# A change to a kernel

A Trainium2 kernel in Tile. Each change is traced through the code before it is run; then its result is given, and at the end why.

## The inputs

From the reference program:

~~~python
kernel_name = 'mk_seq_postln_d1_jaxref_r8_f17f9a'
_drawn_inputs = setup_inputs
def setup_inputs(seed: int=0):
    np.random.seed(seed)
    _w = jnp.asarray
    def _L0_attn_setup():
        import jax, jax.numpy as jnp
        import numpy as np
        H, KV, HD, HID = (32, 8, 128, 512)
        THETA, FACTOR, HI_FF, LO_FF, ORIG_MAX = (500000.0, 8.0, 4.0, 1.0, 1024)
        def _llama3_inv_freq():
            inv = 1.0 / THETA ** (np.arange(0, HD, 2, dtype=np.float64) / HD)
            wavelen = 2.0 * np.pi / inv
            low_wl = ORIG_MAX / LO_FF
            high_wl = ORIG_MAX / HI_FF
            smooth = (ORIG_MAX / wavelen - LO_FF) / (HI_FF - LO_FF)
            scaled = np.where(wavelen > low_wl, inv / FACTOR, inv)
            mid = (wavelen <= low_wl) & (wavelen >= high_wl)
            scaled = np.where(mid, (1 - smooth) * inv / FACTOR + smooth * inv, scaled)
            return scaled.astype(np.float32)
        def _rope_cos_sin(T):
            inv = _llama3_inv_freq()
            pos = np.arange(T, dtype=np.float32)
            freqs = pos[:, None] * inv[None, :]
            emb = np.concatenate([freqs, freqs], axis=-1)
            return (jnp.asarray(np.cos(emb)), jnp.asarray(np.sin(emb)))
        def _rotate_half(x):
            x1, x2 = jnp.split(x, 2, axis=-1)
            return jnp.concatenate([-x2, x1], axis=-1)
        key = jax.random.key(seed)
        ks = jax.random.split(key, 5)
        s = 1.0 / np.sqrt(HID)
        return {'x': jax.random.normal(ks[0], (1, 256, HID), jnp.float32), 'wq': jax.random.normal(ks[1], (HID, H * HD), jnp.float32) * s, 'wk': jax.random.normal(ks[2], (HID, KV * HD), jnp.float32) * s, 'wv': jax.random.normal(ks[3], (HID, KV * HD), jnp.float32) * s, 'wo': jax.random.normal(ks[4], (H * HD, HID), jnp.float32) * s}
    _L0_attn_in = _L0_attn_setup()
    def _L0_ffn_setup():
        import jax, jax.numpy as jnp
        import numpy as np
        RMS_EPS = 1e-05
        key = jax.random.key(seed)
        k1, k2, k3, k4 = jax.random.split(key, 4)
        B, S, H, I = (1, 256, 512, 1792)
        x = jax.random.normal(k1, (B, S, H), dtype=jnp.float32)
        ln_w = jnp.ones((H,), dtype=jnp.float32)
        gate_w = jax.random.normal(k2, (I, H), dtype=jnp.float32) * 0.02
        up_w = jax.random.normal(k3, (I, H), dtype=jnp.float32) * 0.02
        down_w = jax.random.normal(k4, (H, I), dtype=jnp.float32) * 0.02
        return {'x': x, 'ln_w': ln_w, 'gate_w': gate_w, 'up_w': up_w, 'down_w': down_w}
    _L0_ffn_in = _L0_ffn_setup()
    _d = {'L0_attn_x': _L0_attn_in['x'], 'L0_attn_wq': _L0_attn_in['wq'], 'L0_attn_wk': _L0_attn_in['wk'], 'L0_attn_wv': _L0_attn_in['wv'], 'L0_attn_wo': _L0_attn_in['wo'], 'L0_ffn_ln_w': _L0_ffn_in['ln_w'], 'L0_ffn_gate_w': _L0_ffn_in['gate_w'], 'L0_ffn_up_w': _L0_ffn_in['up_w'], 'L0_ffn_down_w': _L0_ffn_in['down_w']}
    _x0 = _d['L0_attn_x']
    _d['L0_attn_x'] = jax.random.normal(jax.random.fold_in(jax.random.key(seed), 1), (1, 1024, 512), dtype=_x0.dtype)
    del _x0
    return _d
def setup_inputs(seed=0):
    import zlib
    import numpy as np
    out = dict(_drawn_inputs(seed))
    spreads = {'L0_ffn_ln_w': (1.0, 0.2)}
    factors = {}
    for name, (base, spread) in spreads.items():
        noise = np.random.default_rng([zlib.crc32(name.encode()), seed]).standard_normal(out[name].shape)
        drawn = base * np.exp(spread * noise) if base else spread * noise
        out[name] = jnp.asarray(drawn.astype(out[name].dtype))
    for name, factor in factors.items():
        out[name] = (out[name] * factor).astype(out[name].dtype)
    return out
~~~

## The kernel

This version passes the check below.

~~~python
import math
from contextlib import ExitStack
import concourse.bass as bass
import concourse.tile as tile
from concourse import mybir
from concourse._compat import with_exitstack
from concourse.masks import make_identity
F32 = mybir.dt.float32
AF = mybir.ActivationFunctionType
ALU = mybir.AluOpType
AX = mybir.AxisListType
PSUM = bass.MemoryType.PSUM
P = 128
T = 1024
HID = 512
HEADS = 32
KV = 8
HD = 128
REP = HEADS // KV
INNER = 1792
NT = T // P
NC = HID // P
NI = INNER // P
W = 512
Q = 32
B = P // Q
EPS = 1e-5
MASKED = -3.0e38
@with_exitstack
def kernel_body(
    ctx: ExitStack,
    tc: tile.TileContext,
    x: bass.AP,
    wq: bass.AP,
    wk: bass.AP,
    wv: bass.AP,
    wo: bass.AP,
    ln_w: bass.AP,
    gate_t: bass.AP,
    up_t: bass.AP,
    down_t: bass.AP,
    rope_cos: bass.AP,
    rope_sin: bass.AP,
    out: bass.AP,
):
    nc = tc.nc
    scale = 1.0 / math.sqrt(HD)
    const = ctx.enter_context(tc.tile_pool(name="const", bufs=1))
    keep = ctx.enter_context(tc.tile_pool(name="keep", bufs=1))
    wp = ctx.enter_context(tc.tile_pool(name="wp", bufs=4))
    small = ctx.enter_context(tc.tile_pool(name="small", bufs=8))
    ps_s = ctx.enter_context(tc.tile_pool(name="ps_s", bufs=2, space=PSUM))
    ps_m = ctx.enter_context(tc.tile_pool(name="ps_m", bufs=4, space=PSUM))
    def pair(name):
        return ps_s.tile([P, 2 * W], F32, tag="pair", name=name)
    def mbank(name):
        return ps_m.tile([P, W], F32, tag="mbank", name=name)
    def stat(tag, name):
        return small.tile([P, 1], F32, tag=tag, name=name)
    def weight(name, src):
        rows, cols = src.shape
        t = wp.tile([P, 4, W], F32, tag="w", name=name)
        nc.sync.dma_start(
            t[:, : rows // P, :cols], src.rearrange("(c p) f -> p c f", p=P)
        )
        return t
    res = [keep.tile([P, HID], F32, tag=f"res{i}", name=f"res{i}") for i in range(NT)]
    for i in range(NT):
        nc.sync.dma_start(res[i], x[i * P : (i + 1) * P, :])
    ident = const.tile([P, P], F32, tag="ident", name="ident")
    make_identity(nc, ident)
    mask = const.tile([P, Q], F32, tag="mask", name="mask")
    nc.gpsimd.memset(mask, 0.0)
    for h in range(REP):
        nc.gpsimd.affine_select(
            mask[h * Q : (h + 1) * Q, :],
            mask[h * Q : (h + 1) * Q, :],
            pattern=[[-1, Q]],
            base=0,
            channel_multiplier=1,
            compare_op=ALU.is_ge,
            fill=MASKED,
        )
    eps = const.tile([P, 1], F32, tag="eps", name="eps")
    nc.gpsimd.memset(eps, EPS)
    lnw = const.tile([P, NC], F32, tag="lnw", name="lnw")
    with ExitStack() as att:
        ap = att.enter_context(tc.tile_pool(name="ap", bufs=1))
        pp = att.enter_context(tc.tile_pool(name="pp", bufs=3))
        xp = att.enter_context(tc.tile_pool(name="xp", bufs=1))
        yp = att.enter_context(tc.tile_pool(name="yp", bufs=3))
        op = att.enter_context(tc.tile_pool(name="op", bufs=2))
        cos = ap.tile([P, T], F32, tag="cos", name="cos")
        sin = ap.tile([P, T], F32, tag="sin", name="sin")
        xT = ap.tile([P, NC, T], F32, tag="xT", name="xT")
        def group_weights(g):
            wk_g = ap.tile([P, NC, HD], F32, tag="wk", name=f"wk{g}")
            nc.sync.dma_start(
                wk_g,
                wk[:, g * HD : (g + 1) * HD].rearrange("(c p) f -> p c f", p=P),
            )
            cols = slice(g * REP * HD, (g + 1) * REP * HD)
            return wk_g, weight(f"wq{g}", wq[:, cols]), weight(f"wo{g}", wo[cols, :])
        wv_h = weight("wv0", wv[:, :W])
        loaded = group_weights(0)
        nc.sync.dma_start(cos, rope_cos)
        nc.sync.dma_start(sin, rope_sin)
        nc.sync.dma_start(lnw, ln_w.rearrange("(c p) -> p c", p=P))
        for i in range(NT):
            pt = mbank(f"xt_ps{i}").rearrange("p (c t) -> p c t", c=NC)
            for c in range(NC):
                nc.tensor.transpose(pt[:, c, :], res[i][:, c * P : (c + 1) * P], ident)
            nc.vector.tensor_copy(xT[:, :, i * P : (i + 1) * P], pt)
        def values(h, w):
            v = ap.tile([P, NT, W], F32, tag="v", name=f"v{h}")
            for j in range(NT):
                pv = mbank(f"v_ps{h}_{j}")
                for c in range(NC):
                    nc.tensor.matmul(
                        pv,
                        lhsT=xT[:, c, j * P : (j + 1) * P],
                        rhs=w[:, c, :],
                        start=(c == 0),
                        stop=(c == NC - 1),
                    )
                nc.scalar.copy(v[:, j, :], pv)
            return v
        def project(dst, w, cols, name):
            for h in range(T // W):
                ts = slice(h * W, (h + 1) * W)
                ps = mbank(f"{name}_ps{h}")
                for c in range(NC):
                    nc.tensor.matmul(
                        ps,
                        lhsT=w[:, c, cols],
                        rhs=xT[:, c, ts],
                        start=(c == 0),
                        stop=(c == NC - 1),
                    )
                a = op.tile([P, W], F32, tag="rope_a", name=f"{name}_a{h}")
                b = op.tile([P, W], F32, tag="rope_b", name=f"{name}_b{h}")
                nc.vector.tensor_tensor(a, ps, cos[:, ts], ALU.mult)
                nc.vector.tensor_tensor(b[:64, :], ps[64:, :], sin[64:, ts], ALU.mult)
                nc.vector.tensor_tensor(b[64:, :], ps[:64, :], sin[:64, ts], ALU.mult)
                nc.gpsimd.tensor_tensor(dst(h, a), dst(h, a, a), dst(h, a, b), ALU.add)
        def keys_at(kT):
            def at(h, _, src=None):
                return kT[:, h * W : (h + 1) * W] if src is None else src
            return at
        def queries_at(qT, head):
            def at(h, _, src=None):
                if src is None:
                    n = W // Q
                    return qT[:, h * n : (h + 1) * n, head, :]
                return src.rearrange("p (n q) -> p n q", q=Q)
            return at
        def scores(g, t, qT, kT, x):
            n = (t + 1) * Q
            u = f"{g}_{t}"
            s = pair(f"s{u}")
            for k0 in range(0, n, W):
                k1 = min(n, k0 + W)
                nc.tensor.matmul(
                    s[:, k0:k1],
                    lhsT=qT[:, t, :, :].rearrange("p h q -> p (h q)"),
                    rhs=kT[:, k0:k1],
                    start=True,
                    stop=True,
                )
            nc.vector.tensor_tensor(s[:, t * Q : n], s[:, t * Q : n], mask, ALU.add)
            nmax = stat("nmax", f"nmax{u}")
            nc.vector.tensor_reduce(nmax, s[:, :n], AX.X, ALU.max, negate=True)
            p = pp.tile([P, T], F32, tag="p", name=f"p{u}")
            total = stat("total", f"total{u}")
            nc.scalar.activation(p[:, :n], s[:, :n], AF.Exp, bias=nmax, accum_out=total)
            share = stat("share", f"share{u}")
            nc.vector.reciprocal(share, total)
            nc.gpsimd.tensor_scalar(
                p[:, :n], p[:, :n], share, 1.0, ALU.mult, ALU.mult
            )
            nc.vector.transpose(
                x[:, : t + 1, t % B, :],
                p[:, :n].rearrange("p (b k) -> p b k", k=Q),
            )
        def gather(g, i, x):
            y = yp.tile([P, NT, REP, P], F32, tag="y", name=f"y{g}_{i}")
            for h in range(REP):
                for b in range(B):
                    nc.sync.dma_start(
                        y[b * Q : (b + 1) * Q, : i + 1, h, :],
                        x[h * Q : (h + 1) * Q, b : B * (i + 1) : B, :, :].rearrange(
                            "p j t q -> p j (t q)"
                        ),
                    )
            return y
        def values_steps(g, i, y):
            u = f"{g}_{i}"
            bank = []
            oT = op.tile([P, REP, P], F32, tag="oT", name=f"oT{u}")
            col = (g % 4) * HD
            def weigh(j):
                if j == 0:
                    bank.append(mbank(f"o{u}"))
                o = bank[0]
                nc.tensor.matmul(
                    o,
                    lhsT=vs[g // 4][:, j, col : col + HD],
                    rhs=y[:, j, :, :].rearrange("p h q -> p (h q)"),
                    start=(j == 0),
                    stop=(j == i),
                )
                if j == i:
                    nc.scalar.copy(oT.rearrange("p h q -> p (h q)"), o)
            return [lambda j=j: weigh(j) for j in range(i + 1)], oT
        def project_out(g, i, oT, wo_g):
            y = mbank(f"y{g}_{i}")
            for h in range(REP):
                nc.tensor.matmul(
                    y,
                    lhsT=oT[:, h, :],
                    rhs=wo_g[:, h, :],
                    start=(h == 0),
                    stop=(h == REP - 1),
                )
            nc.vector.tensor_tensor(res[i], y, res[i], ALU.add)
        vs = {0: values(0, wv_h)}
        steps, after, ready = [], None, None
        for g in range(KV):
            wk_g, wq_g, wo_g = loaded
            nc.gpsimd.tensor_scalar(wk_g, wk_g, scale, 1.0, ALU.mult, ALU.mult)
            kT = ap.tile([P, T], F32, tag="kT", name=f"kT{g}")
            project(keys_at(kT), wk_g, slice(0, HD), f"k{g}")
            qT = ap.tile([P, T // Q, REP, Q], F32, tag="qT", name=f"qT{g}")
            for h in range(REP):
                project(queries_at(qT, h), wq_g, slice(h * HD, (h + 1) * HD), f"q{g}_{h}")
            if g + 1 == KV // 2:
                wv_h = weight("wv1", wv[:, W:])
            if g + 1 < KV:
                loaded = group_weights(g + 1)
            for i in range(NT):
                if g == KV // 2 and i == 1:
                    vs[1] = values(1, wv_h)
                x = xp.tile([P, T // Q, B, Q], F32, tag="x", name=f"x{g}_{i}")
                for b in range(1, B):
                    nc.gpsimd.memset(x[:, i * B + b, :b, :], 0.0)
                for b in range(B):
                    scores(g, i * B + b, qT, kT, x)
                    if b == 0 and ready is not None:
                        project_out(*ready)
                        ready = None
                    if b:
                        for step in steps[
                            (b - 1) * len(steps) // 3 : b * len(steps) // 3
                        ]:
                            step()
                ready = after
                y = gather(g, i, x)
                steps, oT = values_steps(g, i, y)
                after = (g, i, oT, wo_g)
        if ready is not None:
            project_out(*ready)
        for step in steps:
            step()
        project_out(*after)
    with ExitStack() as ffn:
        fp = ffn.enter_context(tc.tile_pool(name="fp", bufs=1))
        gp = ffn.enter_context(tc.tile_pool(name="gp", bufs=3))
        nT = fp.tile([P, NC, T], F32, tag="nT", name="nT")
        hT = fp.tile([P, NI, T], F32, tag="hT", name="hT")
        def statistics(i, name):
            parts = small.tile([P, 6], F32, tag="bn", name=f"{name}_bn{i}")
            nc.vector.bn_stats(parts, res[i])
            mv = small.tile([P, 2], F32, tag="mv", name=f"{name}_mv{i}")
            nc.vector.bn_aggr(mv, parts)
            return mv
        def rstd(var, factor, name):
            r = stat("rstd", name)
            nc.scalar.activation(r, var, AF.Sqrt, bias=eps, scale=factor)
            nc.vector.reciprocal(r, r)
            return r
        for i in range(NT):
            mv = statistics(i, "ln1")
            r = rstd(mv[:, 1:2], 1.0, f"ln1_r{i}")
            nc.vector.tensor_scalar(
                res[i], res[i], mv[:, 0:1], r, ALU.subtract, ALU.mult
            )
            sq = gp.tile([P, HID], F32, tag="sq", name=f"sq{i}")
            total = stat("total", f"sqsum{i}")
            nc.scalar.activation(sq, res[i], AF.Square, accum_out=total)
            r = rstd(total, 1.0 / HID, f"rms_r{i}")
            n = gp.tile([P, HID], F32, tag="n", name=f"n{i}")
            nc.vector.tensor_scalar(n, res[i], r, None, ALU.mult)
            pt = mbank(f"nt_ps{i}").rearrange("p (c t) -> p c t", c=NC)
            for c in range(NC):
                nc.tensor.transpose(pt[:, c, :], n[:, c * P : (c + 1) * P], ident)
            for c in range(NC):
                nc.vector.tensor_scalar(
                    nT[:, c, i * P : (i + 1) * P],
                    pt[:, c, :],
                    lnw[:, c : c + 1],
                    None,
                    ALU.mult,
                )
        for i0 in range(0, INNER, W):
            i1 = min(INNER, i0 + W)
            wg = weight(f"wg{i0}", gate_t[:, i0:i1])
            wu = weight(f"wu{i0}", up_t[:, i0:i1])
            for m in range(i0 // P, i1 // P):
                cols = slice(m * P - i0, (m + 1) * P - i0)
                for h in range(T // W):
                    ts = slice(h * W, (h + 1) * W)
                    gu = pair(f"gu{m}_{h}")
                    for k, w in enumerate((wg, wu)):
                        for c in range(NC):
                            nc.tensor.matmul(
                                gu[:, k * W : (k + 1) * W],
                                lhsT=w[:, c, cols],
                                rhs=nT[:, c, ts],
                                start=(c == 0),
                                stop=(c == NC - 1),
                            )
                    s = gp.tile([P, W], F32, tag="silu", name=f"silu{m}_{h}")
                    nc.scalar.activation(s, gu[:, :W], AF.Silu)
                    nc.vector.tensor_tensor(hT[:, m, ts], gu[:, W:], s, ALU.mult)
        wd = [
            weight(f"wd{i0}", down_t[i0 : min(INNER, i0 + W), :])
            for i0 in range(0, INNER, W)
        ]
        for i in range(NT):
            y = mbank(f"f{i}")
            for m in range(NI):
                nc.tensor.matmul(
                    y,
                    lhsT=hT[:, m, i * P : (i + 1) * P],
                    rhs=wd[m // 4][:, m % 4, :],
                    start=(m == 0),
                    stop=(m == NI - 1),
                )
            nc.vector.tensor_tensor(res[i], y, res[i], ALU.add)
            mv = statistics(i, "ln2")
            r = rstd(mv[:, 1:2], 1.0, f"ln2_r{i}")
            o = gp.tile([P, HID], F32, tag="o", name=f"o{i}")
            nc.vector.tensor_scalar(o, res[i], mv[:, 0:1], r, ALU.subtract, ALU.mult)
            nc.sync.dma_start(out[i * P : (i + 1) * P, :], o)
def _rope_tables():
    import numpy as np
    theta, factor, hi_ff, lo_ff, orig_max = 500000.0, 8.0, 4.0, 1.0, 1024
    inv = 1.0 / theta ** (np.arange(0, HD, 2, dtype=np.float64) / HD)
    wavelen = 2.0 * np.pi / inv
    low_wl = orig_max / lo_ff
    high_wl = orig_max / hi_ff
    smooth = (orig_max / wavelen - lo_ff) / (hi_ff - lo_ff)
    scaled = np.where(wavelen > low_wl, inv / factor, inv)
    mid = (wavelen <= low_wl) & (wavelen >= high_wl)
    scaled = np.where(mid, (1 - smooth) * inv / factor + smooth * inv, scaled)
    freqs = np.arange(T, dtype=np.float32)[:, None] * scaled.astype(np.float32)[None, :]
    cos, sin = np.cos(freqs).T, np.sin(freqs).T
    return (
        np.ascontiguousarray(np.concatenate([cos, cos])),
        np.ascontiguousarray(np.concatenate([sin, -sin])),
    )
def kernel(**inputs):
    import numpy as np
    from concourse import bacc
    from concourse.bass_utils import run_bass_kernel_spmd
    given = {k: np.asarray(a) for k, a in inputs.items()}
    cos, sin = _rope_tables()
    arrays = {
        "x": given["L0_attn_x"].reshape(T, HID),
        "wq": given["L0_attn_wq"],
        "wk": given["L0_attn_wk"],
        "wv": given["L0_attn_wv"],
        "wo": given["L0_attn_wo"],
        "ln_w": given["L0_ffn_ln_w"],
        "gate_t": given["L0_ffn_gate_w"].T,
        "up_t": given["L0_ffn_up_w"].T,
        "down_t": given["L0_ffn_down_w"].T,
        "rope_cos": cos,
        "rope_sin": sin,
    }
    arrays = {k: np.ascontiguousarray(a) for k, a in arrays.items()}
    nc = bacc.Bacc("TRN2", target_bir_lowering=False, num_devices=1)
    args = [
        nc.dram_tensor(k, a.shape, mybir.dt.from_np(a.dtype), kind="ExternalInput").ap()
        for k, a in arrays.items()
    ]
    out = nc.dram_tensor("out", (T, HID), F32, kind="ExternalOutput").ap()
    with tile.TileContext(nc) as tc:
        kernel_body(tc, *args, out)
    r = run_bass_kernel_spmd(nc, [arrays], core_ids=[0])
    return r.results[0]["out"].reshape(1, T, HID)
~~~

## The check

Each version is built for the chip and then run in the instruction-level simulator with its race detector on. The run must end, and the outputs must be finite and agree with the reference within bounds. A version can fail by a data race, a semaphore race, a deadlock, NaN or inf, wrong values, a read of memory that it has not written, or a refusal by the build. The simulator fills memory that was never written with NaN and refuses most reads of bytes that still belong to an earlier tile. Tile gives a tile its slot at its first write; tiles of one tag take their slots in the order in which the code first writes them, while other ready work may be reordered; a deadlock over slots is found when the kernel is built.

## Change 1, to the kernel above

~~~diff
--- before.py
+++ after.py
@@ -24,6 +24,9 @@
 W = 512
 Q = 32
 B = P // Q
+VW = 2 * HD
+LAG = 2
+WB = 3
 EPS = 1e-5
 MASKED = -3.0e38
 @with_exitstack
@@ -47,7 +50,7 @@
     scale = 1.0 / math.sqrt(HD)
     const = ctx.enter_context(tc.tile_pool(name="const", bufs=1))
     keep = ctx.enter_context(tc.tile_pool(name="keep", bufs=1))
-    wp = ctx.enter_context(tc.tile_pool(name="wp", bufs=4))
+    wp = ctx.enter_context(tc.tile_pool(name="wp", bufs=WB))
     small = ctx.enter_context(tc.tile_pool(name="small", bufs=8))
     ps_s = ctx.enter_context(tc.tile_pool(name="ps_s", bufs=2, space=PSUM))
     ps_m = ctx.enter_context(tc.tile_pool(name="ps_m", bufs=4, space=PSUM))
@@ -87,12 +90,19 @@
     with ExitStack() as att:
         ap = att.enter_context(tc.tile_pool(name="ap", bufs=1))
         pp = att.enter_context(tc.tile_pool(name="pp", bufs=3))
-        xp = att.enter_context(tc.tile_pool(name="xp", bufs=1))
+        xp = att.enter_context(tc.tile_pool(name="xp", bufs=2))
         yp = att.enter_context(tc.tile_pool(name="yp", bufs=3))
         op = att.enter_context(tc.tile_pool(name="op", bufs=2))
         cos = ap.tile([P, T], F32, tag="cos", name="cos")
         sin = ap.tile([P, T], F32, tag="sin", name="sin")
         xT = ap.tile([P, NC, T], F32, tag="xT", name="xT")
+        def value_weights(h):
+            wv_h = ap.tile([P, NC, VW], F32, tag="wv", name=f"wv{h}")
+            nc.sync.dma_start(
+                wv_h,
+                wv[:, h * VW : (h + 1) * VW].rearrange("(c p) f -> p c f", p=P),
+            )
+            return wv_h
         def group_weights(g):
             wk_g = ap.tile([P, NC, HD], F32, tag="wk", name=f"wk{g}")
             nc.sync.dma_start(
@@ -101,7 +111,7 @@
             )
             cols = slice(g * REP * HD, (g + 1) * REP * HD)
             return wk_g, weight(f"wq{g}", wq[:, cols]), weight(f"wo{g}", wo[cols, :])
-        wv_h = weight("wv0", wv[:, :W])
+        wv_h = value_weights(0)
         loaded = group_weights(0)
         nc.sync.dma_start(cos, rope_cos)
         nc.sync.dma_start(sin, rope_sin)
@@ -112,9 +122,9 @@
                 nc.tensor.transpose(pt[:, c, :], res[i][:, c * P : (c + 1) * P], ident)
             nc.vector.tensor_copy(xT[:, :, i * P : (i + 1) * P], pt)
         def values(h, w):
-            v = ap.tile([P, NT, W], F32, tag="v", name=f"v{h}")
+            v = ap.tile([P, NT, VW], F32, tag="v", name=f"v{h}")
             for j in range(NT):
-                pv = mbank(f"v_ps{h}_{j}")
+                pv = mbank(f"v_ps{h}_{j}")[:, :VW]
                 for c in range(NC):
                     nc.tensor.matmul(
                         pv,
@@ -197,14 +207,14 @@
             u = f"{g}_{i}"
             bank = []
             oT = op.tile([P, REP, P], F32, tag="oT", name=f"oT{u}")
-            col = (g % 4) * HD
+            col = (g % 2) * HD
             def weigh(j):
                 if j == 0:
                     bank.append(mbank(f"o{u}"))
                 o = bank[0]
                 nc.tensor.matmul(
                     o,
-                    lhsT=vs[g // 4][:, j, col : col + HD],
+                    lhsT=vs[g // 2][:, j, col : col + HD],
                     rhs=y[:, j, :, :].rearrange("p h q -> p (h q)"),
                     start=(j == 0),
                     stop=(j == i),
@@ -224,7 +234,11 @@
                 )
             nc.vector.tensor_tensor(res[i], y, res[i], ALU.add)
         vs = {0: values(0, wv_h)}
-        steps, after, ready = [], None, None
+        pending, ready = [], None
+        def finish_one():
+            g, i, y, wo_g = pending.pop(0)
+            steps, oT = values_steps(g, i, y)
+            return steps, (g, i, oT, wo_g)
         for g in range(KV):
             wk_g, wq_g, wo_g = loaded
             nc.gpsimd.tensor_scalar(wk_g, wk_g, scale, 1.0, ALU.mult, ALU.mult)
@@ -233,35 +247,34 @@
             qT = ap.tile([P, T // Q, REP, Q], F32, tag="qT", name=f"qT{g}")
             for h in range(REP):
                 project(queries_at(qT, h), wq_g, slice(h * HD, (h + 1) * HD), f"q{g}_{h}")
-            if g + 1 == KV // 2:
-                wv_h = weight("wv1", wv[:, W:])
+            if g % 2:
+                wv_h = value_weights(g // 2 + 1) if g + 1 < KV else None
             if g + 1 < KV:
                 loaded = group_weights(g + 1)
             for i in range(NT):
-                if g == KV // 2 and i == 1:
-                    vs[1] = values(1, wv_h)
+                if g and g % 2 == 0 and i == LAG:
+                    vs[g // 2] = values(g // 2, wv_h)
                 x = xp.tile([P, T // Q, B, Q], F32, tag="x", name=f"x{g}_{i}")
                 for b in range(1, B):
                     nc.gpsimd.memset(x[:, i * B + b, :b, :], 0.0)
+                steps, after = finish_one() if len(pending) == LAG else ([], None)
                 for b in range(B):
                     scores(g, i * B + b, qT, kT, x)
                     if b == 0 and ready is not None:
                         project_out(*ready)
-                        ready = None
                     if b:
                         for step in steps[
                             (b - 1) * len(steps) // 3 : b * len(steps) // 3
                         ]:
                             step()
                 ready = after
-                y = gather(g, i, x)
-                steps, oT = values_steps(g, i, y)
-                after = (g, i, oT, wo_g)
-        if ready is not None:
+                pending.append((g, i, gather(g, i, x), wo_g))
+        while pending:
             project_out(*ready)
-        for step in steps:
-            step()
-        project_out(*after)
+            steps, ready = finish_one()
+            for step in steps:
+                step()
+        project_out(*ready)
     with ExitStack() as ffn:
         fp = ffn.enter_context(tc.tile_pool(name="fp", bufs=1))
         gp = ffn.enter_context(tc.tile_pool(name="gp", bufs=3))
~~~

### Trace

1. The diff, hunk by hunk.
   - Constants: `VW = 2 * HD` = 256, `LAG = 2`, `WB = 3`.
   - Pool `wp` (tag "w", 8192 bytes per partition per slot) goes from 4 slots to 3.
   - Pool `xp` (tag "x", 16384 bytes) goes from 1 slot to 2. `value_weights(h)` is new: tag "wv" in `ap`, one slot, columns h*256 to (h+1)*256 of `wv`.
   - `wv_h = value_weights(0)` replaces a tile of tag "w".
   - `values`: `v` shrinks to [P, 8, 256], and the PSUM output is the first 256 columns of an `mbank`.
   - `values_steps`: `col` uses g % 2, and `vs` is indexed by g // 2.
   - State: a `pending` list and `finish_one()`.
   - Group loop: wv is loaded on odd g, `values` runs at even g and i == LAG, values steps lag by two, and a drain loop ends it.

2. SBUF space, in bytes per partition, during attention.
   - const: 512+128+32+32 = 704. keep: 8*2048 = 16384. wp: 3*8192 = 24576. small: 6 tags*8*32 = 1536. Subtotal 43200.
   - ap: cos 4096, sin 4096, xT 16384, wv 4096, wk 2048, v 8192, kT 4096, qT 16384, which is 59392. pp: 12288. xp: 32768. yp: 3*16384 = 49152. op: 6*2048 = 12288. Subtotal 165888.
   - The total is 209088. The Trainium skill (SBUF) gives 224 KiB less 16 KiB of descriptor scratch, about 208 KiB. That leaves about 3,700 bytes, so it fits. The FFN pools (nT 16384, hT 57344, gp 24576) replace the attention pools and are smaller.

3. Value weights. At g=1, 3 and 5, `value_weights(g // 2 + 1)` loads 1, 2 and 3; at g=7 the value is None and is not used. The columns reach 4*256 = 1024 = KV*HD. The single "wv" slot is rewritten at g=1 after `values(0)`, and at g=3 after `values(1)`, which ran at g=2, i=2. Each rewrite follows the last reader in code order, so Tile's tracking orders the pair.

4. Single slot of `v`. Does `values(1)` need a slot whose readers come later?
   - At g=2 `pending` enters i=0 as [(1,6),(1,7)]. i=0 finishes (1,6) and i=1 finishes (1,7), with 8 steps split at 0, 2, 5 and 8, so all of them run by b=3.
   - At i=2 `vs[g // 2] = values(g // 2, wv_h)` stands before `finish_one()` pops (2,0), whose `weigh` reads `vs[1]`. The old `v` has no later reader, so this closes. The index (g=3: `vs[1]`, col 128) matches columns 384 to 511 of `wv`, head 3.

5. The lag.
   - g=0, i=0 and 1: `steps` is [], `after` is None. i=2 pops (0,0) and `ready` becomes (0,0); i=3 projects it at b=0. The removed `ready = None` changes nothing, because `ready = after` runs after every b loop.
   - A one-step list gives slices 0:0, 0:0 and 0:1, so it runs.
   - Drain: `ready` is (7,5) and pending is [(7,6),(7,7)]. The loop projects (7,5), finishes (7,6), projects (7,6), finishes (7,7); the last line projects (7,7). Every block is projected exactly once.

6. `y`, `x` and `oT`. At iteration n the steps read y(n-2), y(n-1) waits, and `gather` writes y(n) into the slot of y(n-3), whose steps ran an iteration earlier: three slots suffice. x(n) reuses the slot of x(n-2), whose gather is already in the code. The memsets and transposes still fill every block below 4(i+1). For `oT`, (n-2) is written while (n-3) is projected: two slots suffice.

7. Tag "w" in attention with three slots. wq0, wo0 and wq1 take them, and wo1 takes wq0's after the projections of group 0. At g=1, wq2 takes wq1's slot after its projections, and wo2 needs the slot of wo0.
   - The last reader of wo0 is `project_out(0,7)`, at g=1, i=2, b=0, later in the code than the wo2 load. Is that a cycle?
   - `project_out(0,7)` needs wo0, `vs[0]`, y(0,7), an `mbank` and `oT`. None of these depends on wo2 or on a later "w" tile. The gathers share the sync queue with the load, but only the load waits for the slot; other ready work may be placed ahead of it. No cycle follows here.

8. Tag "w" in the FFN, gate and up. The loop makes `wg` and `wu` for i0 = 0, 512, 1024 and 1536. Slots go to wg0, wu0, wg512; wu512 waits for wg0 or wu0, whose last readers are the m=3 matmuls, which do not need wu512. The later passes behave the same way and drain.

9. Tag "w" for the down weights. The list is built whole:
   `weight(f"wd{i0}", down_t[i0 : min(INNER, i0 + W), :])` over `range(0, INNER, W)`. INNER = 1792 gives i0 = 0, 512, 1024, 1536: four tiles. After the last gate and up tiles drain, wd0, wd512 and wd1024 hold all three slots. Can wd1536 get one?
   - A slot opens only after the last reader of one of the three. The reads are `rhs=wd[m // 4][:, m % 4, :]`, inside `for i in range(NT)`. So wd0 is last read by f7 at m=3, wd512 by f7 at m=7, wd1024 by f7 at m=11.
   - f0 reads wd[3] at m=12 and 13 (NI = 14), which needs wd1536 written.
   - Might the matmuls of f7 go ahead of that? f7 needs an `mbank`; the pool has 4 and tags are first written in order. f0 to f3 can take the banks, and f4 must wait for one to be released, by `nc.vector.tensor_tensor(res[i], y, res[i], ALU.add)`. That add needs m=12 and 13, hence wd1536. So f7 cannot start.
   - The cycle: the wd1536 load waits for the release of a "w" slot, that waits for f7's matmuls, those wait for an `mbank` from f0 to f3, and those wait for wd1536. Reordering does not open it.

10. Check of the old count: with `bufs=4` the four down tiles fit exactly, so the same list had a slot per tile. The `w` tile dropped from attention (wv) did not lower the FFN peak, which stays four.

11. Weighing. The space, value schedule, lag and drain hold. The attention part's forward wait on wo0 also resolves. The FFN's four simultaneously live down tiles in three slots form a cycle on every schedule, and a deadlock over slots is found at the build, before any value is computed. The forecast is a deadlock at the allocation of wd1536.

Verdict before the run: it deadlocks (chance of passing: 2 in 100).

### Result

The version deadlocked.

~~~text
DeadlockException: Deadlock detected!
Tile wd1536_7315 (needed by I-7316, InstDMACopy from kernel.py::66) is waiting for a slot of tag 'w' of pool 'wp' (bufs=3); all of that tag's slots are held by wd0_7309, wd1024_7313, wd512_7311.
Tile f4_7421 (needed by I-7422, InstMatmult from kernel.py::345) is waiting for a slot of tag 'mbank' of pool 'ps_m' (bufs=4); all of that tag's slots are held by f0_7317, f1_7343, f2_7369, f3_7395.
If the tiles on a line above must be live at the same time, raise bufs= for their tag or give some of them another tag.
  line 401, in kernel: with tile.TileContext(nc) as tc:
~~~

## Trying a fix

Steps 9 and 11 found this fault. The message's line for wd1536_7315 is step 9's fourth down tile, refused while wd0_7309, wd512_7311 and wd1024_7313 hold the three slots. The line for f4_7421 is step 9's wait on the four banks held by f0 to f3. `WB = 3` set it off.

~~~diff
--- before.py
+++ after.py
@@ -61,7 +61,7 @@
     def stat(tag, name):
         return small.tile([P, 1], F32, tag=tag, name=name)
-    def weight(name, src):
+    def weight(name, src, pool=wp):
         rows, cols = src.shape
-        t = wp.tile([P, 4, W], F32, tag="w", name=name)
+        t = pool.tile([P, 4, W], F32, tag="w", name=name)
         nc.sync.dma_start(
             t[:, : rows // P, :cols], src.rearrange("(c p) f -> p c f", p=P)
@@ -279,4 +279,5 @@
         fp = ffn.enter_context(tc.tile_pool(name="fp", bufs=1))
         gp = ffn.enter_context(tc.tile_pool(name="gp", bufs=3))
+        dp = ffn.enter_context(tc.tile_pool(name="dp", bufs=4))
         nT = fp.tile([P, NC, T], F32, tag="nT", name="nT")
         hT = fp.tile([P, NI, T], F32, tag="hT", name="hT")
@@ -337,5 +338,5 @@
                     nc.vector.tensor_tensor(hT[:, m, ts], gu[:, W:], s, ALU.mult)
         wd = [
-            weight(f"wd{i0}", down_t[i0 : min(INNER, i0 + W), :])
+            weight(f"wd{i0}", down_t[i0 : min(INNER, i0 + W), :], dp)
             for i0 in range(0, INNER, W)
         ]
~~~

Pool `dp` gives each of the four down tiles its own slot, so no load waits on f7. `WB = 3` and the second `x` slot stay; `WB = 4` would need 217280 bytes in attention, above the limit of about 208 KiB. The FFN holds 43200 + 73728 + 24576 + 32768 = 174272 bytes, which fits. The remaining risk is a race or wrong value in the new lag schedule that the build failure hid, though steps 3 to 6 recount soundly. Chance of passing: 91 in 100.

The patched version passed the check.

The run confirms that the four down tiles in `dp` remove the cycle and that no race or wrong value of the lag schedule was hidden behind it; the patched version was not run on a chip. The patch cures the fault and keeps `WB = 3`, both `x` slots and the lag. It gives up 32768 bytes per partition of FFN space, while the three `wp` slots go unused by the down tiles.

## Why change 1 failed

The deciding rule, from the code and the message: tiles of one tag live together must not outnumber its slots. The unchanged `wd` lines were protected by `bufs=4` on `wp`.

The build stops while the instructions are being ordered, so no program exists and nothing reaches a chip.

The trace in hindsight. The forecast was right, for the real cause. Step 9 decided it. The recount gives 209088 bytes in attention and about 3,700 left, and `project_out(0,7)` at g=1, i=2.

Step 7 left the wo2 wait on wo0 as resolving, partly on the freedom of other ready work to go ahead. The message lists no attention tile, and the patched version keeps `wp` at three slots, which settles that doubt as far as the build and simulator go. The lag, `xp` and `vs` changes, and the unchanged three slots of `yp`, also stand in the patched version.

To carry over. When a change lowers the `bufs` of a pool, count for each phase that uses the pool the tiles of each tag that are live together, above all those made in a list before the loop that reads every one of them.
